# A change to a kernel

A Trainium2 kernel in Tile for eight cores. Each change is traced through the code before it is run; then its result is given, and at the end why.

## The reference

~~~python
import numpy as np
import jax
import jax.numpy as jnp
def _softmax(x, axis=-1):
    return jax.nn.softmax(x, axis=axis)
def _gelu(x):
    return jax.nn.gelu(x, approximate=True)
def _silu(x):
    return jax.nn.silu(x)
def _sigmoid(x):
    return jax.nn.sigmoid(x)
def _layernorm(x, axis=-1, eps=1e-05):
    m = jnp.mean(x, axis=axis, keepdims=True)
    v = jnp.var(x, axis=axis, keepdims=True)
    return (x - m) / jnp.sqrt(v + eps)
def _scatter_add(tgt, idx, src, axis=0):
    return tgt.at[idx].add(src)
def _segment_sum(src, seg, n):
    return jax.ops.segment_sum(src, seg, n)
kernel_name = 'mk_seq_preln_d1_jaxref_r4_24ad5a'
def setup_float32(seed: int=0):
    np.random.seed(seed)
    _w = jnp.asarray
    def _L0_attn_setup():
        import jax, jax.numpy as jnp
        import numpy as np
        import math
        DIM = 256
        NUM_HEADS = 16
        HEAD_DIM = DIM // NUM_HEADS
        MAX_BIAS = 8.0
        SCALE = HEAD_DIM ** (-0.5)
        def _alibi_slopes(n):
            def pow2(n):
                start = 2.0 ** (-2.0 ** (-(math.log2(n) - 3)))
                return [start * start ** i for i in range(n)]
            if math.log2(n).is_integer():
                return pow2(n)
            c = 2 ** math.floor(math.log2(n))
            return pow2(c) + _alibi_slopes(2 * c)[0::2][:n - c]
        def _rotate_half(t):
            t1, t2 = jnp.split(t, 2, axis=-1)
            return jnp.concatenate([-t2, t1], axis=-1)
        key = jax.random.key(0)
        k1, k2, k3, k4 = jax.random.split(key, 4)
        B, N, C = (2, 512, DIM)
        x = jax.random.normal(k1, (B, N, C), dtype=jnp.float32)
        qkv_w = jax.random.normal(k2, (3 * C, C), dtype=jnp.float32) * C ** (-0.5)
        proj_w = jax.random.normal(k3, (C, C), dtype=jnp.float32) * C ** (-0.5)
        proj_b = jax.random.normal(k4, (C,), dtype=jnp.float32) * 0.01
        slopes = jnp.asarray(np.array(_alibi_slopes(NUM_HEADS), dtype=np.float32))
        return {'x': x, 'qkv_w': qkv_w, 'proj_w': proj_w, 'proj_b': proj_b, 'slopes': slopes}
    _L0_attn_in = _L0_attn_setup()
    def _L0_ffn_setup():
        import jax, jax.numpy as jnp
        import numpy as np
        key = jax.random.key(0)
        k1, k2, k3, k4, k5 = jax.random.split(key, 5)
        d_in, d_out, r = (256, 256, 32)
        x = jax.random.normal(k1, (8, 2048, d_in), dtype=jnp.float32)
        W = jax.random.normal(k2, (d_out, d_in), dtype=jnp.float32) * (1.0 / np.sqrt(d_in))
        b = jax.random.normal(k3, (d_out,), dtype=jnp.float32) * 0.01
        V_r = jax.random.normal(k4, (d_in, r), dtype=jnp.float32) * (1.0 / np.sqrt(d_in))
        C = jax.random.normal(k5, (d_out, r), dtype=jnp.float32) * (1.0 / np.sqrt(r))
        return {'x': x, 'W': W, 'b': b, 'V_r': V_r, 'C': C}
    _L0_ffn_in = _L0_ffn_setup()
    _d = {'L0_attn_x': _L0_attn_in['x'], 'L0_attn_qkv_w': _L0_attn_in['qkv_w'], 'L0_attn_proj_w': _L0_attn_in['proj_w'], 'L0_attn_proj_b': _L0_attn_in['proj_b'], 'L0_attn_slopes': _L0_attn_in['slopes'], 'L0_ffn_W': _L0_ffn_in['W'], 'L0_ffn_b': _L0_ffn_in['b'], 'L0_ffn_V_r': _L0_ffn_in['V_r'], 'L0_ffn_C': _L0_ffn_in['C']}
    _x0 = _d['L0_attn_x']
    _d['L0_attn_x'] = jax.random.normal(jax.random.fold_in(jax.random.key(0), 1), (32, 512, 256), dtype=_x0.dtype)
    del _x0
    return _d
def reference_float32(L0_attn_x, L0_attn_qkv_w, L0_attn_proj_w, L0_attn_proj_b, L0_attn_slopes, L0_ffn_W, L0_ffn_b, L0_ffn_V_r, L0_ffn_C):
    def _L0_attn_ref(x, qkv_w, proj_w, proj_b, slopes):
        import jax, jax.numpy as jnp
        import numpy as np
        import math
        DIM = 256
        NUM_HEADS = 16
        HEAD_DIM = DIM // NUM_HEADS
        MAX_BIAS = 8.0
        SCALE = HEAD_DIM ** (-0.5)
        def _alibi_slopes(n):
            def pow2(n):
                start = 2.0 ** (-2.0 ** (-(math.log2(n) - 3)))
                return [start * start ** i for i in range(n)]
            if math.log2(n).is_integer():
                return pow2(n)
            c = 2 ** math.floor(math.log2(n))
            return pow2(c) + _alibi_slopes(2 * c)[0::2][:n - c]
        def _rotate_half(t):
            t1, t2 = jnp.split(t, 2, axis=-1)
            return jnp.concatenate([-t2, t1], axis=-1)
        B, N, C = x.shape
        H, D = (NUM_HEADS, HEAD_DIM)
        qkv = (x @ qkv_w.T).reshape(B, N, 3, H, D).transpose(2, 0, 3, 1, 4)
        q, k, v = (qkv[0], qkv[1], qkv[2])
        inv_freq = 1.0 / 10000.0 ** (jnp.arange(0, D, 2, dtype=jnp.float32) / D)
        freqs = jnp.arange(N, dtype=jnp.float32)[:, None] * inv_freq[None, :]
        sin = jnp.tile(jnp.sin(freqs), (1, 2))
        cos = jnp.tile(jnp.cos(freqs), (1, 2))
        q = q * cos + _rotate_half(q) * sin
        k = k * cos + _rotate_half(k) * sin
        attn = jnp.einsum('bhqd,bhkd->bhqk', q, k) * SCALE
        pos = jnp.arange(N, dtype=jnp.float32)
        diff = pos[None, :] - pos[:, None]
        diff = jnp.where(diff > 0, 0.0, diff)
        alibi = diff[None, :, :] * slopes[:, None, None] * MAX_BIAS
        attn = attn + alibi[None]
        w = jax.nn.softmax(attn, axis=-1)
        out = jnp.einsum('bhqk,bhkd->bhqd', w, v)
        out = out.transpose(0, 2, 1, 3).reshape(B, N, C)
        return out @ proj_w.T + proj_b
    def _L0_ffn_ref(x, W, b, V_r, C):
        import jax, jax.numpy as jnp
        import numpy as np
        base = jnp.einsum('bsd,od->bso', x, W) + b
        correction = jnp.einsum('bsr,or->bso', jnp.einsum('bsd,dr->bsr', x, V_r), C)
        return base + correction
    x = L0_attn_x
    x = x + _L0_attn_ref(_layernorm(x, axis=-1), L0_attn_qkv_w, L0_attn_proj_w, L0_attn_proj_b, L0_attn_slopes)
    x = x + _L0_ffn_ref(_layernorm(x, axis=-1), L0_ffn_W, L0_ffn_b, L0_ffn_V_r, L0_ffn_C)
    return x
_drawn_inputs = setup_float32
def setup_float32(seed=0):
    import zlib
    import numpy as np
    out = dict(_drawn_inputs(seed))
    spreads = {}
    factors = {'L0_attn_proj_b': 6.307, 'L0_ffn_b': 8.0}
    for name, (base, spread) in spreads.items():
        noise = np.random.default_rng([zlib.crc32(name.encode()), seed]).standard_normal(out[name].shape)
        drawn = base * np.exp(spread * noise) if base else spread * noise
        out[name] = jnp.asarray(drawn.astype(out[name].dtype))
    for name, factor in factors.items():
        out[name] = (out[name] * factor).astype(out[name].dtype)
    return out
def setup_inputs():
    return {k: jnp.asarray(v).astype(jnp.bfloat16) for k, v in setup_float32(0).items()}
def reference(**inputs):
    out = reference_float32(**{k: v.astype(jnp.float32) for k, v in inputs.items()})
    return jax.tree.map(lambda v: v.astype(jnp.bfloat16), out)
~~~

## The kernel

This version passes the check below.

~~~python
import numpy as np
import ml_dtypes
from contextlib import ExitStack
import concourse.bass as bass
import concourse.tile as tile
from concourse import mybir
F32 = mybir.dt.float32
BF16 = mybir.dt.bfloat16
ALU = mybir.AluOpType
ACTF = mybir.ActivationFunctionType
ET = mybir.EngineType
NB = 4
H = 16
D = 16
C = 256
S = 512
NBLK = 4
G = 4
P = 128
RING = 48
EPS = 1e-5
NU = NB * G * 16
NT = (NU + 2) // 3
SHIFT = 6.0
DIAG = 66.0
RC_MIN = 1e-35
RC_MAX = 1e4
G_MAX = 19.0
N_OK = NB * G * NBLK * 4 + G
FORCE_SLOW = False
def input_shard_spec():
    return {"L0_attn_x": (("core_a", "core_b", "hbm"), None, None)}
def _trig_table():
    inv_freq = 1.0 / 10000.0 ** (np.arange(0, D, 2, dtype=np.float32) / D)
    freqs = np.arange(S, dtype=np.float32)[:, None] * inv_freq[None, :].astype(np.float32)
    cos = np.tile(np.cos(freqs), (1, 2))
    sin = np.sin(freqs)
    trig = np.concatenate([cos, -sin, sin], axis=1).astype(np.float32)
    trig = trig.reshape(NBLK, P, 32).transpose(1, 0, 2).reshape(P, -1)
    k = np.arange(P, dtype=np.float32)
    m = np.minimum(k[:, None] - k[None, :], 0.0)
    return np.ascontiguousarray(np.concatenate([trig, m], axis=1).astype(np.float32))
def _feature_table():
    tok = np.arange(S)
    qb = tok // P
    rel = (tok % P).astype(np.float32)
    f = np.zeros((S, 2, 32), np.float32)
    for kb in range(3):
        after = (qb > kb).astype(np.float32)
        here = (qb == kb).astype(np.float32)
        f[:, 0, 16 + kb] = -after
        f[:, 1, 16 + kb] = here * (P - rel)
        f[:, 0, 19 + kb] = -after * rel
        f[:, 1, 19 + kb] = here
        f[:, 0, 22 + kb] = -after * P * (qb - kb - 1)
        f[:, 1, 22 + kb] = here
    for kb in range(4):
        here = (qb == kb).astype(np.float32)
        f[:, 0, 25 + kb] = here
        f[:, 1, 25 + kb] = -4.0 * DIAG * here
    t = np.broadcast_to(f.reshape(NBLK, P, 2, 1, 32), (NBLK, P, 2, 4, 32))
    t = t.transpose(1, 0, 2, 3, 4).reshape(P, -1)
    return np.ascontiguousarray(t).astype(ml_dtypes.bfloat16)
def kernel(tc: tile.TileContext, ins: dict, outs: list) -> None:
    nc = tc.nc
    with ExitStack() as es:
        _build(tc, nc, ins, outs[0], es)
def _build(tc, nc, ins, out_d, es):
    x_d = ins["L0_attn_x"]
    groups = [list(range(8))]
    cpool = es.enter_context(tc.tile_pool(name="const", bufs=1))
    xpool = es.enter_context(tc.tile_pool(name="xp", bufs=3))
    wpool = es.enter_context(tc.tile_pool(name="work", bufs=2))
    spool = es.enter_context(tc.tile_pool(name="spsum", bufs=2, space=bass.MemoryType.PSUM))
    mpool = es.enter_context(tc.tile_pool(name="mpsum", bufs=2, space=bass.MemoryType.PSUM))
    ident_d = nc.inline_tensor(np.eye(P, dtype=np.float32).astype(ml_dtypes.bfloat16), name="ident_c")
    mask_d = nc.inline_tensor(np.kron(np.eye(8), np.ones((16, 16))).astype(ml_dtypes.bfloat16), name="mask_c")
    trig_d = nc.inline_tensor(_trig_table(), name="trig_c")
    feat_d = nc.inline_tensor(_feature_table(), name="feat_c")
    x_t = {}
    def load_x(b):
        x_t[b] = xpool.tile([P, NBLK, C], BF16, name="x_t")
        nc.sync.dma_start(out=x_t[b][:], in_=x_d[b].rearrange("(k p) c -> p k c", p=P))
    load_x(0)
    ident = cpool.tile([P, P], BF16, name="ident")
    nc.scalar.dma_start(out=ident[:], in_=ident_d[:])
    wq_nat = cpool.tile([P, 6, C], BF16, name="wq_nat")
    wq_v = ins["L0_attn_qkv_w"].rearrange("(j p) c -> p j c", p=P)
    nc.scalar.dma_start(out=wq_nat[:], in_=wq_v)
    trig = cpool.tile([P, NBLK * 32 + P], F32, name="trig")
    nc.sync.dma_start(out=trig[:], in_=trig_d[:])
    sl = cpool.tile([P, H], BF16, name="sl")
    nc.sync.dma_start(out=sl[:], in_=ins["L0_attn_slopes"][:].partition_broadcast(P))
    qk_tok = []
    for g in range(G):
        t = cpool.tile([P, NBLK, 2, 4, 32], BF16, name=f"qk_tok{g}")
        nc.sync.dma_start(out=t[:].rearrange("p a b c d -> p (a b c d)"), in_=feat_d[:])
        qk_tok.append(t)
    pw_nat = cpool.tile([P, 2, C], BF16, name="pw_nat")
    nc.sync.dma_start(out=pw_nat[:], in_=ins["L0_attn_proj_w"].rearrange("(j p) c -> p j c", p=P))
    fw_nat = cpool.tile([P, 2, C], BF16, name="fw_nat")
    nc.sync.dma_start(out=fw_nat[:], in_=ins["L0_ffn_W"].rearrange("(j p) c -> p j c", p=P))
    vc_nat = cpool.tile([P, 2, 2, 32], BF16, name="vc_nat")
    nc.sync.dma_start(out=vc_nat[:, 0], in_=ins["L0_ffn_V_r"].rearrange("(j p) r -> p j r", p=P))
    nc.sync.dma_start(out=vc_nat[:, 1], in_=ins["L0_ffn_C"].rearrange("(j p) r -> p j r", p=P))
    hmask = cpool.tile([P, P], BF16, name="hmask")
    nc.sync.dma_start(out=hmask[:], in_=mask_d[:])
    brow = cpool.tile([P, 2, C], BF16, name="brow")
    one0 = cpool.tile([P, P], BF16, name="one0")
    ones = cpool.tile([P, 1], BF16, name="ones")
    nc.gpsimd.memset(ones[:], 1.0)
    neghalf = cpool.tile([P, NBLK], F32, name="neghalf")
    nc.gpsimd.memset(neghalf[:], -0.5)
    v_aug = [cpool.tile([P, NBLK, H, 32], BF16, name=f"v_aug{i}") for i in range(2)]
    p_ring = cpool.tile([P, RING, S], BF16, name="p_ring")
    e_t = cpool.tile([P, H, P], BF16, name="e_t")
    a_t = cpool.tile([P, H], F32, name="a_t")
    a4 = cpool.tile([P, H], BF16, name="a4")
    wT = cpool.tile([P, 2, 3 * C], BF16, name="wT")
    pT = cpool.tile([P, 2, C], BF16, name="pT")
    fT = cpool.tile([P, 2, C], BF16, name="fT")
    warm = cpool.tile([P, 1], F32, name="warm")
    shift = cpool.tile([P, 1], F32, name="shift")
    nc.gpsimd.memset(shift[:], -SHIFT)
    diag_c = cpool.tile([P, 1], F32, name="diag_c")
    nc.gpsimd.memset(diag_c[:], DIAG)
    rc_all = cpool.tile([P, NB, G, NBLK, 4], F32, name="rc_all")
    cnt = cpool.tile([P, 3], F32, name="cnt")
    tv = trig[:, 0 : NBLK * 32].rearrange("p (k t) -> p k t", k=NBLK)
    mtab = trig[:, NBLK * 32 : NBLK * 32 + P]
    def bank_bf(w=1024):
        return mpool.tile([P, w], BF16, name="ps_bf", tag="m")
    def bank_f():
        return mpool.tile([P, 512], F32, name="ps_f", tag="m")
    lnt = {}
    def ln_stats(key, src):
        st = wpool.tile([P, NBLK, 6], F32, name="st")
        mv = wpool.tile([P, NBLK, 2], F32, name="mv")
        ve = wpool.tile([P, NBLK], F32, name="ve")
        rs = wpool.tile([P, NBLK], F32, name="rs")
        n = src.shape[1]
        for k in range(n):
            nc.vector.bn_stats(out=st[:, k, :], in_=src[:, k, :])
        for k in range(n):
            nc.vector.bn_aggr(out=mv[:, k, :], in_=st[:, k, :])
        nc.vector.tensor_scalar(out=ve[:, 0:n], in0=mv[:, 0:n, 1], scalar1=EPS, scalar2=None, op0=ALU.add)
        nc.gpsimd.tensor_tensor(out=rs[:, 0:n], in0=ve[:, 0:n], in1=neghalf[:, 0:n], op=ALU.pow)
        lnt[key] = (mv, rs)
    def ln_norm(key, src, dst):
        mv, rs = lnt.pop(key)
        for k in range(src.shape[1]):
            nc.vector.tensor_scalar(out=dst[:, k, :], in0=src[:, k, :], scalar1=mv[:, k, 0:1],
                                    scalar2=rs[:, k : k + 1], op0=ALU.subtract, op1=ALU.mult)
    def transpose_tok(src, dst):
        n = src.shape[1]
        ps = bank_bf()
        for k in range(n):
            for cc in range(2):
                o = (cc * n + k) * P
                nc.tensor.transpose(ps[:, o : o + P], src[:, k, cc * P : (cc + 1) * P], ident[:])
        nc.vector.tensor_copy(dst[:], ps[:, 0 : 2 * n * P].rearrange("p (a b) -> p a b", a=2))
    xn_t, xT, qkT, o_tok = {}, {}, {}, {}
    def A1_stats(b):
        ln_stats(("x", b), x_t[b])
    def A1_norm(b):
        xn_t[b] = wpool.tile([P, NBLK, C], BF16, name="xn")
        ln_norm(("x", b), x_t[b], xn_t[b])
    def A2(b):
        xT[b] = wpool.tile([P, 2, S], BF16, name="xT")
        transpose_tok(xn_t.pop(b), xT[b])
    def A3(b, g):
        ps = bank_f()
        for k in range(NBLK):
            for cc in range(2):
                nc.tensor.matmul(ps[:, k * P : (k + 1) * P], lhsT=xT[b][:, cc, k * P : (k + 1) * P],
                                 rhs=wT[:, cc, g * P : (g + 1) * P], start=cc == 0, stop=cc == 1)
        pv = ps[:].rearrange("p (k h d) -> p k h d", k=NBLK, d=D)
        t1 = wpool.tile([P, NBLK, 8, D], BF16, name="t1")
        t2 = wpool.tile([P, NBLK, 8, D], BF16, name="t2")
        nc.vector.tensor_tensor(out=t1[:], in0=pv, in1=tv[:, :, 0:16].unsqueeze(2).to_broadcast([P, NBLK, 8, D]),
                                op=ALU.mult)
        nc.vector.tensor_tensor(out=t2[:, :, :, 0:8], in0=pv[:, :, :, 8:16],
                                in1=tv[:, :, 16:24].unsqueeze(2).to_broadcast([P, NBLK, 8, 8]), op=ALU.mult)
        nc.vector.tensor_tensor(out=t2[:, :, :, 8:16], in0=pv[:, :, :, 0:8],
                                in1=tv[:, :, 24:32].unsqueeze(2).to_broadcast([P, NBLK, 8, 8]), op=ALU.mult)
        nc.vector.tensor_tensor(out=qk_tok[g][:].rearrange("p k w r e -> p k (w r) e")[:, :, :, 0:16],
                                in0=t1[:], in1=t2[:], op=ALU.add)
    def A4(b, half):
        ps = bank_f()
        for kk in range(2):
            k = half * 2 + kk
            for cc in range(2):
                nc.tensor.matmul(ps[:, kk * C : (kk + 1) * C], lhsT=xT[b][:, cc, k * P : (k + 1) * P],
                                 rhs=wT[:, cc, 512:768], start=cc == 0, stop=cc == 1)
        nc.vector.tensor_copy(v_aug[b % 2][:, half * 2 : half * 2 + 2, :, 0:16],
                              ps[:].rearrange("p (k h d) -> p k h d", k=2, d=D))
    def A5(b, g):
        ps = bank_bf()
        for w in range(2):
            for k in range(NBLK):
                o = w * S + k * P
                nc.tensor.transpose(ps[:, o : o + P], qk_tok[g][:, k, w].rearrange("p r e -> p (r e)"), ident[:])
        qkT[b, g] = wpool.tile([P, 2, S], BF16, name="qkT", bufs=6)
        nc.vector.tensor_copy(qkT[b, g][:], ps[:].rearrange("p (a b) -> p a b", a=2))
    units = []
    where = {}
    for b in range(NB):
        if b < NB - 1:
            for g in range(G):
                for kb in range(NBLK):
                    for r in range(4):
                        for qb in range(NBLK):
                            where[b, g, r, kb, qb] = (len(units), qb * P)
                        units.append((b, g, r, [(kb, 0, S)]))
        else:
            for qh in range(2):
                for g in range(G):
                    for j in (qh, 1 - qh):
                        for r in range(4):
                            for i in range(2):
                                for q in range(2):
                                    where[b, g, r, 2 * j + i, 2 * qh + q] = (len(units), i * 256 + q * P)
                            units.append((b, g, r, [(2 * j, qh * 256, 256), (2 * j + 1, qh * 256, 256)]))
    diag_at = {}
    def qk_triple(t):
        u0 = 3 * t
        n = min(3, NU - u0)
        ps = spool.tile([P, 3, S], F32, name="ps_s")
        for i in range(n):
            b, g, r, segs = units[u0 + i]
            kt = qkT[b, g]
            o = 0
            for kb, q0, qn in segs:
                nc.tensor.matmul(ps[:, i, o : o + qn], lhsT=kt[32 * r : 32 * r + 32, 1, kb * P : (kb + 1) * P],
                                 rhs=kt[32 * r : 32 * r + 32, 0, q0 : q0 + qn], start=True, stop=True)
                o += qn
        s0 = u0 % RING
        nc.scalar.activation(out=p_ring[:, s0 : s0 + n, :], in_=ps[:, 0:n, :], func=ACTF.Exp, scale=0.25,
                             bias=shift[:])
        for i in range(n):
            u = u0 + i
            if u % 4 == 3:
                diag_at.setdefault(t + 2, []).append(u - 3)
    def diag(u):
        b, g, r, segs = units[u]
        s = u % RING
        ev = e_t[:, 4 * g : 4 * g + 4, :]
        if len(segs) == 1:
            kb = segs[0][0]
            blk = p_ring[:, s : s + 4, kb * P : (kb + 1) * P]
            nc.gpsimd.tensor_tensor(out=blk, in0=blk, in1=ev, op=ALU.mult)
        elif segs[0][0] * P == segs[0][1]:
            for o in (0, 384):
                blk = p_ring[:, s : s + 4, o : o + P]
                nc.gpsimd.tensor_tensor(out=blk, in0=blk, in1=ev, op=ALU.mult)
    avb = {}
    def AV(b, g, qbs, key):
        if key not in avb:
            avb[key] = mpool.tile([P, NBLK, 4, 32], F32, name="ps_o", tag="m")
        ps = avb[key]
        for qb in qbs:
            for r in range(4):
                for kb in range(NBLK):
                    u, o = where[b, g, r, kb, qb]
                    nc.tensor.matmul(ps[:, qb, r, :], lhsT=p_ring[:, u % RING, o : o + P],
                                     rhs=v_aug[b % 2][:, kb, 4 * g + r, :], start=kb == 0, stop=kb == NBLK - 1)
    def AVn(b, g, q0, qn, key):
        ps = avb.pop(key)
        rc = rc_all[:, b, g, q0 : q0 + qn, :]
        nc.vector.reciprocal(rc, ps[:, q0 : q0 + qn, :, 16])
        ot = o_tok[b, q0]
        nc.vector.tensor_tensor(
            out=ot[:, :, 64 * g : 64 * g + 64].rearrange("p k (r d) -> p k r d", d=D),
            in0=ps[:, q0 : q0 + qn, :, 0:16], in1=rc.unsqueeze(3).to_broadcast([P, qn, 4, D]), op=ALU.mult)
    oT, y_t, hn_t, hT, mine = {}, {}, {}, {}, {}
    def C_ot(b, q0, qn):
        oT[b, q0] = wpool.tile([P, 2, qn * P], BF16, name=f"oT{qn}")
        transpose_tok(o_tok.pop((b, q0)), oT[b, q0])
    def proj_half(src, wt, bias, res, dst, dst0):
        ps = bank_f()
        for kk in range(2):
            k = dst0 + kk
            o = kk * C
            nc.tensor.matmul(ps[:, o : o + C], lhsT=one0[:], rhs=brow[:, bias, :], start=True, stop=False)
            for cc in range(2):
                nc.tensor.matmul(ps[:, o : o + C], lhsT=src[:, cc, k * P : (k + 1) * P], rhs=wt[:, cc, :],
                                 start=False, stop=cc == 1)
        nc.vector.tensor_tensor(out=dst[:, dst0 : dst0 + 2, :], in0=ps[:].rearrange("p (k c) -> p k c", k=2),
                                in1=res, op=ALU.add)
    def C_proj(b, q0, qn, half):
        if half == 0:
            y_t[b, q0] = wpool.tile([P, qn, C], F32, name=f"y{qn}")
        proj_half(oT[b, q0], pT, 0, x_t[b][:, q0 + 2 * half : q0 + 2 * half + 2, :], y_t[b, q0], 2 * half)
    def C_stats(b, q0):
        ln_stats(("y", b, q0), y_t[b, q0])
    def C_norm(b, q0, qn):
        hn_t[b, q0] = wpool.tile([P, qn, C], BF16, name=f"hn{qn}")
        ln_norm(("y", b, q0), y_t[b, q0], hn_t[b, q0])
    def C_ht(b, q0, qn):
        hT[b, q0] = wpool.tile([P, 2, qn * P], BF16, name=f"hT{qn}")
        transpose_tok(hn_t.pop((b, q0)), hT[b, q0])
    def C_ffn(b, q0, qn, half, extra=0):
        if half == 0:
            mine[b, q0] = wpool.tile([P, qn * C + extra], BF16, name=f"mine{qn}")
        proj_half(hT[b, q0], fT, 1, y_t[b, q0][:, 2 * half : 2 * half + 2, :],
                  mine[b, q0][:, 0 : qn * C].rearrange("p (k c) -> p k c", c=C), 2 * half)
    def C_send(b, q0, qn, extra=0):
        ev = wpool.tile([P, 8, qn * C + extra], BF16, name=f"ev{qn}", bufs=1 if qn == 4 else 2)
        with tc.collective(replica_groups=groups, shared_outs=[ev[:]], sems=1) as cc_:
            (recv,) = cc_.sems
            inc = cc_.remote_dma_broadcast_einops(ev[:], mine[b, q0][:], remote_sem=recv, repeat="R p f -> S p R f")
            cc_.wait_inc(recv, inc, acquire=[ev[:]])
        for r in range(8):
            nc.sync.dma_start(out=out_d[r * NB + b, q0 * P : (q0 + qn) * P].rearrange("(k p) c -> p k c", p=P),
                              in_=ev[:, r, 0 : qn * C].rearrange("p (k c) -> p k c", c=C))
        return ev
    CHK0 = (NB - 1) * G * NBLK * 4
    def chk(rc, col):
        n = rc.free_size()
        m1 = wpool.tile([P, n], F32, name=f"m1_{n}")
        m2 = wpool.tile([P, n], F32, name=f"m2_{n}")
        nc.vector.tensor_scalar(out=m1[:], in0=rc, scalar1=RC_MAX, scalar2=None, op0=ALU.is_le)
        nc.vector.scalar_tensor_tensor(out=m2[:], in0=rc, scalar=RC_MIN, in1=m1[:], op0=ALU.is_ge, op1=ALU.mult,
                                       accum_out=cnt[:, col : col + 1])
    def chk_early():
        chk(rc_all[:, 0 : NB - 1].rearrange("p b g k r -> p (b g k r)"), 0)
        nc.vector.tensor_tensor(out=cnt[:, 0:1], in0=cnt[:, 0:1], in1=cnt[:, 2:3], op=ALU.add)
    def chk_late():
        chk(rc_all[:, NB - 1].rearrange("p g k r -> p (g k r)"), 1)
        nc.vector.tensor_scalar(out=mine[3, 2][:, 2 * C : 2 * C + 16], in0=cnt[:, 0:1].to_broadcast([P, 16]), scalar1=cnt[:, 1:2],
                                scalar2=float(N_OK), op0=ALU.add, op1=ALU.not_equal)
    gm = cpool.tile([P, 2, G, P], BF16, name="gm")
    def g1():
        ps = bank_f()
        for g in range(G):
            for cc in range(2):
                w = wT[:, cc, g * P : (g + 1) * P]
                nc.tensor.matmul(ps[:, g * P : (g + 1) * P], lhsT=w, rhs=w, start=cc == 0, stop=cc == 1)
        nc.vector.tensor_tensor(out=gm[:, 0], in0=ps[:].rearrange("p (g e) -> p g e", g=G),
                                in1=hmask[:].unsqueeze(1).to_broadcast([P, G, P]), op=ALU.mult)
    def g_sq():
        ps = bank_f()
        for g in range(G):
            nc.tensor.matmul(ps[:, g * P : (g + 1) * P], lhsT=gm[:, 0, g], rhs=gm[:, 0, g], start=True, stop=True)
        nc.vector.tensor_copy(gm[:, 1], ps[:].rearrange("p (g e) -> p g e", g=G))
    def g_chk():
        ps = bank_f()
        for g in range(G):
            nc.tensor.matmul(ps[:, g * P : (g + 1) * P], lhsT=gm[:, 1, g], rhs=gm[:, 1, g], start=True, stop=True)
        gs = wpool.tile([P, G], F32, name="gs")
        nc.vector.tensor_reduce(out=gs[:], in_=ps[:].rearrange("p (g e) -> p g e", g=G), op=ALU.add,
                                axis=mybir.AxisListType.X, apply_absolute_value=True)
        gc = wpool.tile([P, G], F32, name="gc")
        nc.vector.tensor_scalar(out=gc[:], in0=gs[:], scalar1=G_MAX, scalar2=None, op0=ALU.is_le)
        nc.vector.reduce_sum(cnt[:, 2:3], gc[:], axis=mybir.AxisListType.X)
    def flag_of(ev):
        tot = wpool.tile([P, 1], F32, name="tot")
        totb = wpool.tile([P, 1], BF16, name="totb")
        nc.vector.reduce_sum(tot[:], ev[:, :, 2 * C], axis=mybir.AxisListType.X)
        nc.vector.tensor_scalar(out=totb[:], in0=tot[:], scalar1=0.0, scalar2=None,
                                op0=ALU.not_equal)
        ps = bank_f()
        nc.tensor.matmul(ps[0:1, 0:1], lhsT=totb[:], rhs=ones[:], start=True, stop=True)
        fl = wpool.tile([1, 1], mybir.dt.int32, name="fl")
        nc.vector.tensor_scalar(out=fl[:], in0=ps[0:1, 0:1], scalar1=-1.0 if FORCE_SLOW else 0.5, scalar2=None,
                                op0=ALU.is_ge)
        return fl
    def slow_path():
        mb = wpool.tile([P, P], BF16, name="mb", bufs=1)
        mN = wpool.tile([P, P], F32, name="mN", bufs=1)
        a32 = wpool.tile([P, H], F32, name="a32", bufs=1)
        nc.vector.tensor_copy(mb[:], mtab)
        nc.vector.tensor_scalar(out=a32[:], in0=sl[:], scalar1=32.0, scalar2=None, op0=ALU.mult)
        ps = bank_bf()
        nc.tensor.transpose(ps[:, 0:P], mb[:], ident[:])
        nc.vector.tensor_copy(mN[:], ps[:, 0:P])
        for b in range(NB):
            load_x(b)
            A1_stats(b)
            A1_norm(b)
            A2(b)
            A4(b, 0)
            A4(b, 1)
            o_tok[b, 0] = wpool.tile([P, NBLK, C], BF16, name="o_tok4")
            for g in range(G):
                A3(b, g)
                A5(b, g)
                kt = qkT[b, g]
                po = bank_f()
                pov = po[:].rearrange("p (k r e) -> p k r e", k=NBLK, r=4)
                for qb in range(NBLK):
                    for r in range(4):
                        h = 4 * g + r
                        sp = spool.tile([P, 3, S], F32, name="ps_s")
                        nc.tensor.matmul(sp[:, 0, :], lhsT=kt[32 * r : 32 * r + 32, 0, qb * P : (qb + 1) * P],
                                         rhs=kt[32 * r : 32 * r + 32, 1, :], start=True, stop=True)
                        ss = wpool.tile([P, S], F32, name="ss")
                        nc.vector.tensor_copy(ss[:], sp[:, 0, :])
                        dg = slice(qb * P, (qb + 1) * P)
                        nc.vector.scalar_tensor_tensor(out=ss[:, dg], in0=mN[:], scalar=a32[:, h : h + 1],
                                                       in1=ss[:, dg], op0=ALU.mult, op1=ALU.add)
                        mx = wpool.tile([P, 1], F32, name="mx")
                        nc.vector.reduce_max(mx[:], ss[:], axis=mybir.AxisListType.X)
                        nc.vector.tensor_scalar(out=mx[:], in0=mx[:], scalar1=-0.25, scalar2=None, op0=ALU.mult)
                        pr = wpool.tile([P, S], BF16, name="pr")
                        nc.scalar.activation(out=pr[:], in_=ss[:], func=ACTF.Exp, scale=0.25, bias=mx[:])
                        pt = bank_bf()
                        for kb in range(NBLK):
                            nc.tensor.transpose(pt[:, kb * P : (kb + 1) * P], pr[:, kb * P : (kb + 1) * P], ident[:])
                        prT = wpool.tile([P, S], BF16, name="prT")
                        nc.vector.tensor_copy(prT[:], pt[:, 0:S])
                        for kb in range(NBLK):
                            nc.tensor.matmul(pov[:, qb, r, :], lhsT=prT[:, kb * P : (kb + 1) * P],
                                             rhs=v_aug[b % 2][:, kb, h, :], start=kb == 0, stop=kb == NBLK - 1)
                avb[b, g] = pov
                AVn(b, g, 0, NBLK, (b, g))
            C_ot(b, 0, 4)
            C_proj(b, 0, 4, 0)
            C_proj(b, 0, 4, 1)
            C_stats(b, 0)
            C_norm(b, 0, 4)
            C_ht(b, 0, 4)
            C_ffn(b, 0, 4, 0)
            C_ffn(b, 0, 4, 1)
            C_send(b, 0, 4)
    def w_qkv(cc):
        ps = bank_bf()
        for j in range(6):
            nc.tensor.transpose(ps[:, j * P : (j + 1) * P], wq_nat[:, j, cc * P : (cc + 1) * P], ident[:])
        eng = nc.vector.tensor_copy if cc == 0 else nc.scalar.copy
        wv = wT[:, cc, 0:512].rearrange("p (g w e) -> p w g e", g=G, w=2)
        eng(wv, ps[:, 0:512].rearrange("p (w g e) -> p w g e", w=2, g=G))
        eng(wT[:, cc, 512:768], ps[:, 512:768])
    def w_proj():
        ps = bank_bf()
        for cc in range(2):
            for j in range(2):
                o = cc * C + j * P
                nc.tensor.transpose(ps[:, o : o + P], pw_nat[:, j, cc * P : (cc + 1) * P], ident[:])
        nc.vector.tensor_copy(pT[:], ps[:, 0:512].rearrange("p (a b) -> p a b", a=2))
    vcT = cpool.tile([32, 2, C], BF16, name="vcT")
    def w_vc():
        ps = bank_bf()
        for w in range(2):
            for j in range(2):
                o = w * C + j * P
                nc.tensor.transpose(ps[0:32, o : o + P], vc_nat[:, w, j, :], ident[:])
        nc.vector.tensor_copy(vcT[:], ps[0:32, 0:512].rearrange("p (a b) -> p a b", a=2))
    def w_ffn():
        ps = bank_f()
        for cc in range(2):
            for j in range(2):
                o = cc * C + j * P
                nc.tensor.matmul(ps[:, o : o + P], lhsT=fw_nat[:, j, cc * P : (cc + 1) * P], rhs=ident[:],
                                 start=True, stop=False)
                nc.tensor.matmul(ps[:, o : o + P], lhsT=vcT[:, 0, cc * P : (cc + 1) * P],
                                 rhs=vcT[:, 1, j * P : (j + 1) * P], start=False, stop=True)
        nc.vector.tensor_copy(fT[:], ps[:].rearrange("p (a b) -> p a b", a=2))
    def feat_scale(g, eng):
        av = a4[:, 4 * g : 4 * g + 4].unsqueeze(1).unsqueeze(3)
        tq = qk_tok[g][:, :, 0, :, 16:19]
        tk = qk_tok[g][:, :, 1, :, 19:25]
        eng.tensor_tensor(out=tq, in0=tq, in1=av.to_broadcast([P, NBLK, 4, 3]), op=ALU.mult)
        eng.tensor_tensor(out=tk, in0=tk, in1=av.to_broadcast([P, NBLK, 4, 6]), op=ALU.mult)
    with tc.manual_schedule(engines={ET.PE, ET.DVE, ET.Pool, ET.Activation}):
        nc.vector.memset(warm[:], 0.0)
        nc.scalar.activation(out=warm[:], in_=warm[:], func=ACTF.Exp)
        w_qkv(0)
        w_qkv(1)
        A1_stats(0)
        nc.vector.tensor_scalar(out=a_t[:], in0=sl[:], scalar1=8.0, scalar2=None, op0=ALU.mult)
        nc.vector.tensor_scalar(out=a4[:], in0=sl[:], scalar1=32.0, scalar2=None, op0=ALU.mult)
        feat_scale(0, nc.gpsimd)
        for i in range(2):
            nc.gpsimd.memset(v_aug[i][:], 0.0)
            nc.gpsimd.memset(v_aug[i][:, :, :, 16:17], 1.0)
            feat_scale(i + 1, nc.gpsimd)
        feat_scale(3, nc.gpsimd)
        nc.gpsimd.memset(brow[:], 0.0)
        nc.gpsimd.memset(one0[:], 0.0)
        nc.gpsimd.memset(one0[0:1, :], 1.0)
        nc.sync.dma_start(out=brow[0:1, 0, :], in_=ins["L0_attn_proj_b"][:].unsqueeze(0))
        nc.sync.dma_start(out=brow[0:1, 1, :], in_=ins["L0_ffn_b"][:].unsqueeze(0))
        A1_norm(0)
        A2(0)
        A3(0, 0)
        for h in range(H):
            nc.scalar.activation(out=e_t[:, h, :], in_=mtab, func=ACTF.Exp, scale=a_t[:, h : h + 1],
                                 bias=diag_c[:])
        A5(0, 0)
        for b in range(1, NB):
            load_x(b) if b < 3 else None
        plan = {}
        def at(t, fn, *a):
            plan.setdefault(int(t), []).append((fn, a))
        def new_o(b, q0, qn):
            o_tok[b, q0] = wpool.tile([P, qn, C], BF16, name=f"o_tok{qn}")
        tb = [64 * b / 3 for b in range(NB + 1)]
        at(0, A4, 0, 0)
        at(1, A4, 0, 1)
        at(2, A3, 0, 1)
        at(3, A5, 0, 1)
        at(5, A3, 0, 2)
        at(6, A5, 0, 2)
        at(6, w_proj)
        at(7, w_vc)
        at(10, A3, 0, 3)
        at(11, A5, 0, 3)
        at(11, w_ffn)
        for b in range(NB):
            t0 = tb[b]
            if b < NB - 1:
                for g in range(G):
                    tl = (b * 64 + g * 16 + 15) // 3
                    if g == 0:
                        at(tl + 3, new_o, b, 0, NBLK)
                    at(tl + 3, AV, b, g, (0, 1), (b, g))
                    at(tl + 4, AV, b, g, (2, 3), (b, g))
                    at(tl + 4, AVn, b, g, 0, NBLK, (b, g))
            else:
                for qh in range(2):
                    for g in range(G):
                        tl = (b * 64 + qh * 32 + g * 8 + 7) // 3
                        if g == 0:
                            at(tl + 3, new_o, b, 2 * qh, 2)
                        at(tl + 3, AV, b, g, (2 * qh, 2 * qh + 1), (b, g, qh))
                        at(tl + 3, AVn, b, g, 2 * qh, 2, (b, g, qh))
            if b < NB - 1:
                n = b + 1
                if n == 3:
                    at(t0, load_x, 3)
                at(t0 + 1, A1_stats, n)
                at(t0 + 3, A1_norm, n)
                at(t0 + 4, A2, n)
                at(t0 + 7, A4, n, 0)
                at(t0 + 10, A4, n, 1)
                at(t0 + 12, A3, n, 0)
                at(t0 + 15, A5, n, 0)
                at(t0 + 16, A3, n, 1)
                at(t0 + 18, A5, n, 1)
                at(t0 + 22, A3, n, 2)
                at(t0 + 23, A5, n, 2)
                at(t0 + 27, A3, n, 3)
                at(t0 + 28, A5, n, 3)
            if b > 0:
                p = b - 1
                at(t0 + 5, C_ot, p, 0, 4)
                at(t0 + 6, C_proj, p, 0, 4, 0)
                at(t0 + 7, C_proj, p, 0, 4, 1)
                at(t0 + 8, C_stats, p, 0)
                at(t0 + 10, C_norm, p, 0, 4)
                at(t0 + 11, C_ht, p, 0, 4)
                at(t0 + 13, C_ffn, p, 0, 4, 0)
                at(t0 + 14, C_ffn, p, 0, 4, 1)
                at(t0 + 15, C_send, p, 0, 4)
        t = tb[3] + 64 / 6 + 5
        at(t, C_ot, 3, 0, 2)
        at(t + 1, C_proj, 3, 0, 2, 0)
        at(t + 1, C_stats, 3, 0)
        at(t + 3, C_norm, 3, 0, 2)
        at(t + 3, C_ht, 3, 0, 2)
        at(t + 4, C_ffn, 3, 0, 2, 0)
        at(t + 5, C_send, 3, 0, 2)
        e = NT + 6
        at(e, C_ot, 3, 2, 2)
        at(e, C_proj, 3, 2, 2, 0)
        at(e, C_stats, 3, 2)
        at(e, C_norm, 3, 2, 2)
        at(e, C_ht, 3, 2, 2)
        at(e, C_ffn, 3, 2, 2, 0, 16)
        at(e, chk_late)
        at(tb[3] + 12, chk_early)
        at(36, g1)
        at(37, g_sq)
        at(38, g_chk)
        for t in range(max(max(plan), NT) + 4):
            if t < NT:
                qk_triple(t)
            for u in diag_at.pop(t, []):
                diag(u)
            for fn, a in plan.pop(t, []):
                fn(*a)
        evl = C_send(3, 2, 2, 16)
        fl = flag_of(evl)
    bad = nc.values_load(fl[0:1, 0:1], min_val=0, max_val=1)
    with tc.If(bad > 0):
        slow_path()
~~~

## The check

Each version is built for the chip and then run in the instruction-level simulator with its race detector on. The run must end, and the outputs must be finite and agree with the reference within bounds. A version can fail by a data race, a semaphore race, a deadlock, NaN or inf, wrong values, a read of memory that it has not written, or a refusal by the build. The simulator fills memory that was never written with NaN and refuses most reads of bytes that still belong to an earlier tile. Tile gives a tile its slot at its first write; tiles of one tag take their slots in the order in which the code first writes them, while other ready work may be reordered; a deadlock over slots is found when the kernel is built.

## Change 1, to the kernel above

~~~diff
--- before.py
+++ after.py
@@ -27,7 +27,7 @@
 RC_MAX = 1e4
 G_MAX = 19.0
 N_OK = NB * G * NBLK * 4 + G
-FORCE_SLOW = False
+FORCE_SLOW = True
 def input_shard_spec():
     return {"L0_attn_x": (("core_a", "core_b", "hbm"), None, None)}
 def _trig_table():
~~~

### Trace

1. The diff has one hunk: `FORCE_SLOW = False` becomes `True`. The name is read once, in `flag_of`, in `scalar1=-1.0 if FORCE_SLOW else 0.5`. No tile, tag, shape or semaphore is edited. What changes is the value in `fl` and, through it, `tc.If(bad > 0)`.

2. Value of the flag. `totb` is 0 or 1 per partition, and the matmul with `ones` puts a count between 0 and 128 in `ps[0:1, 0:1]`. The compare `is_ge -1.0` holds for every such count, so `fl` is 1. `values_load(..., max_val=1)` admits 1. Every core therefore enters `slow_path()`, and all eight agree, since the constant is the same on each. No core is left alone in the collective of `C_send`.

3. Build. `slow_path()` is traced inside the `If` in both versions, so its tiles, slots and operand checks were already met by the passing build. The immediate -1.0 replaces 0.5 in the same VectorE instruction, which reads one PSUM operand; that stays legal. What is new is execution of the block.

4. Are all bytes read in the block written? `sl`, `mtab` and `ident` come from DMAs before the schedule. `v_aug[i]` was set by `memset(v_aug[i][:], 0.0)` and `memset(v_aug[i][:, :, :, 16:17], 1.0)`; `A4` rewrites only columns 0:16. `qk_tok[g]` holds its features in columns 16:32, and `A3` rewrites only 0:16. `pT`, `fT`, `brow` and `one0` are left from the fast part. `avb[b, g] = pov` is popped by `AVn` with key `(b, g)`. Nothing unwritten is found.

5. PSUM in the block. `po` is one bank, and each `(qb, r)` runs four matmuls, `start=kb == 0`, on its own 32 columns before the next group starts. A later `start` clears bits over the bank but not data, as the Trainium skill's PSUM page states, so finished groups survive. `pt` takes the other slot of tag `m` while `po` lives. `sp[:, 0, :]` is 512 fp32, one bank. This holds.

6. Do the second stores to `out_d` collide with the first? Both are traced DMAs on the same DRAM tensor, whose write-after-write dependencies are tracked. `ev4` has `bufs=1`, and its remote writes go through `shared_outs=[ev[:]]` with `wait_inc(..., acquire=[ev[:]])`. How the collective builder orders peers is not printed, so no fault is drawn from it.

7. Does the slow score equal the reference's? The matmul contracts all 32 rows: `lhsT=kt[32 * r : 32 * r + 32, 0, ...]` against `kt[32 * r : 32 * r + 32, 1, :]`. Rows 0:16 give q·k. Rows 16:25 give the ALiBi term for past blocks. Rows 25:29 give `f[:, 0, 25 + kb] = here` times `f[:, 1, 25 + kb] = -4.0 * DIAG * here`, which is -264 whenever query and key share a block. `feat_scale` touches only 16:19 and 19:25, so -264 stands; bf16 represents it exactly.

8. Who removes the -264? In the fast path it becomes -66 after `scale=0.25`, and `e_t` is built with `bias=diag_c[:]`, that is +66, then multiplied in by `diag`. The slow path does not use `e_t`. Its correction is `scalar_tensor_tensor(out=ss[:, dg], in0=mN[:], scalar=a32[:, h : h + 1], in1=ss[:, dg], op0=mult, op1=add)`. `mN` is the transpose of `mtab`, min(k-q, 0), holding no DIAG; `a32` is 32·slope. So `ss[:, dg]` keeps -264, with only ALiBi added.

9. Trips by hand. First, b=0, g=0, qb=0, r=0: keys 0..127 carry -66 in the exponent, keys 128..511 carry bias 0. The row max comes from a later block, and own-block weights are near e^-66, so a quarter of the keys vanish. Middle, qb=1: later blocks win the same way. Last, qb=3, h=15, slope 2^-8, bias 0.031 per position: block 2 is at most 255 positions back, about -8 against -66, so the nearest keys are dropped and attention moves to past blocks. Steep heads in qb=3 can still choose the diagonal when the past block is below -66, so the error is not uniform, but it covers most rows.

10. Could this be NaN? Off-diagonal exponents are finite, the max is subtracted, each row sum is at least about 1, and column 16 of `pov` is positive. Values stay finite. The wrong attention, of the order of v, passes through `C_proj`, the second norm and the FFN, and these rows are stored over the correct ones.

11. Weighing: the missing +DIAG is certain on every schedule; the unprinted collective ordering inside the branch is only a possible risk. The forecast is finite but wrong outputs.

Verdict before the run: it gives wrong values (chance of passing: 8 in 100).

### Result

The version gave wrong values.

~~~text
AssertionError: relative error 2.139598e-01 > 2e-2
assert 0.21395982741937825 < 0.02
~~~

## Trying a fix

Steps 7 and 8 found this: the relative error 2.139598e-01 against 2e-2 comes from the uncancelled -264 in `ss[:, dg]`. A repair must add `4.0 * DIAG` there, before `reduce_max`; changing the features would break the fast path, and `mN` is multiplied by the slope.

~~~diff
--- before.py
+++ after.py
@@ -398,4 +398,5 @@
                         nc.vector.tensor_copy(ss[:], sp[:, 0, :])
                         dg = slice(qb * P, (qb + 1) * P)
+                        nc.vector.tensor_scalar(out=ss[:, dg], in0=ss[:, dg], scalar1=4.0 * DIAG, scalar2=None, op0=ALU.add)
                         nc.vector.scalar_tensor_tensor(out=ss[:, dg], in0=mN[:], scalar=a32[:, h : h + 1],
                                                        in1=ss[:, dg], op0=ALU.mult, op1=ALU.add)
~~~

The added 264 cancels the feature product exactly, in fp32 and before the row maximum, so each own-block score is q·k plus the ALiBi term from `mN`. The patch takes no tile and no slot, and the in-place VectorE add is ordered by the dependencies on `ss`. What remains is a second fault that the wrong values hid: a rounding loss in the branch. This looks unlikely, so a pass is expected. Chance of passing: 88 in 100.

The patched version passed the check.

The run confirms that `4.0 * DIAG` was all the branch lacked for the check; the patched version was not run on a chip. It cures the fault, keeps the forced branch and gives up no order. "Cancels the feature product exactly" is too strong: fp32 sums near -264 have already rounded q·k. "Changing the features would break the fast path" holds for `_feature_table`; clearing columns 25:29 of `qk_tok[g]` inside `slow_path()` would also serve (not run).

## Why change 1 failed

An offset folded into operands that two paths share must be taken out in each path, unless it is equal over a whole softmax row, where the normalization cancels it; -264 stands on the own-block keys alone. `_feature_table` puts this one into `qk_tok`; the fast path removes it through `diag_c` in `e_t`, and the slow path had no such line.

The same slow lines stand in the passing kernel, where `FORCE_SLOW = False` and, most likely, passing checks left the branch untaken. Had a check tripped there, the output would have been wrong (not run).

A chip should give wrong values too (not run), since the code's arithmetic causes them.

The trace in hindsight. The forecast was right. Steps 7 and 8 decided it, and both hold. Recounted, -4·66 is -264, a quarter of it is -66, the last slope is 2^-8, and 255·0.03125 is about 8.

Step 6 left the collective's ordering open because the builder is not printed. The patched version runs the same branch and passes, so that doubt is settled for the simulator, as are the operand, slot and unwritten-read checks of steps 3 to 5; on a chip it is not run.

To carry over. When a switch sends execution into a fallback that shares prepared operands with the main path, list every offset folded into those operands and find what in the fallback takes each one out, a line or a normalization that cancels it.
